# A change to a kernel

A Trainium2 kernel in Tile for eight cores. Each change is traced through the code before it is run; then its result is given, and at the end why.

## The inputs

From the reference program:

~~~python
kernel_name = 'mk_prb_d1_jaxref_r8_88ab10'
_drawn_inputs = setup_float32
def setup_float32(seed: int=0):
    np.random.seed(seed)
    _w = jnp.asarray
    def _L0_attn_setup():
        import jax, jax.numpy as jnp
        import numpy as np
        N_HEAD = 16
        D_MODEL = 256
        key = jax.random.key(0)
        ks = jax.random.split(key, 9)
        B, T, C = (2, 256, D_MODEL)
        s = 1.0 / np.sqrt(C)
        return {'idx': jax.random.normal(ks[0], (B, T, C), dtype=jnp.float32), 'Wq': jax.random.normal(ks[1], (C, C), dtype=jnp.float32) * s, 'bq': jnp.zeros((C,), dtype=jnp.float32), 'Wk': jax.random.normal(ks[2], (C, C), dtype=jnp.float32) * s, 'bk': jnp.zeros((C,), dtype=jnp.float32), 'Wv': jax.random.normal(ks[3], (C, C), dtype=jnp.float32) * s, 'bv': jnp.zeros((C,), dtype=jnp.float32), 'Wo': jax.random.normal(ks[4], (C, C), dtype=jnp.float32) * s, 'bo': jnp.zeros((C,), dtype=jnp.float32)}
    _L0_attn_in = _L0_attn_setup()
    def _L0_ffn_setup():
        import jax, jax.numpy as jnp
        import numpy as np
        NUM_EXPERTS = 8
        TOP_K = 2
        HIDDEN = 256
        INTER = 256
        SWIGLU_LIMIT = 7.0
        BATCH, SEQ = (4, 256)
        key = jax.random.key(0)
        k0, k1, k2, k3, k4 = jax.random.split(key, 5)
        x = jax.random.normal(k0, (BATCH, SEQ, HIDDEN), jnp.float32)
        Wr = jax.random.normal(k1, (HIDDEN, NUM_EXPERTS), jnp.float32) * 0.02
        Wg = jax.random.normal(k2, (NUM_EXPERTS, HIDDEN, INTER), jnp.float32) * 0.02
        Wu = jax.random.normal(k3, (NUM_EXPERTS, HIDDEN, INTER), jnp.float32) * 0.02
        Wd = jax.random.normal(k4, (NUM_EXPERTS, INTER, HIDDEN), jnp.float32) * 0.02
        return {'hidden_states': x, 'Wr': Wr, 'Wg': Wg, 'Wu': Wu, 'Wd': Wd}
    _L0_ffn_in = _L0_ffn_setup()
    _d = {'L0_attn_idx': _L0_attn_in['idx'], 'L0_attn_Wq': _L0_attn_in['Wq'], 'L0_attn_bq': _L0_attn_in['bq'], 'L0_attn_Wk': _L0_attn_in['Wk'], 'L0_attn_bk': _L0_attn_in['bk'], 'L0_attn_Wv': _L0_attn_in['Wv'], 'L0_attn_bv': _L0_attn_in['bv'], 'L0_attn_Wo': _L0_attn_in['Wo'], 'L0_attn_bo': _L0_attn_in['bo'], 'L0_ffn_Wr': _L0_ffn_in['Wr'], 'L0_ffn_Wg': _L0_ffn_in['Wg'], 'L0_ffn_Wu': _L0_ffn_in['Wu'], 'L0_ffn_Wd': _L0_ffn_in['Wd']}
    _x0 = _d['L0_attn_idx']
    _d['L0_attn_idx'] = jax.random.normal(jax.random.fold_in(jax.random.key(0), 1), (4, 1024, 256), dtype=_x0.dtype)
    del _x0
    return _d
def setup_float32(seed=0):
    import zlib
    import numpy as np
    out = dict(_drawn_inputs(seed))
    spreads = {'L0_attn_bq': (0.0, 0.72),
     'L0_attn_bk': (0.0, 0.8),
     'L0_attn_bv': (0.0, 0.1),
     'L0_attn_bo': (0.0, 0.1)}
    factors = {'L0_ffn_Wr': 5.54, 'L0_ffn_Wg': 4.828, 'L0_ffn_Wu': 4.769, 'L0_ffn_Wd': 4.777}
    for name, (base, spread) in spreads.items():
        noise = np.random.default_rng([zlib.crc32(name.encode()), seed]).standard_normal(out[name].shape)
        drawn = base * np.exp(spread * noise) if base else spread * noise
        out[name] = jnp.asarray(drawn.astype(out[name].dtype))
    for name, factor in factors.items():
        out[name] = (out[name] * factor).astype(out[name].dtype)
    return out
def setup_inputs():
    return {k: jnp.asarray(v).astype(jnp.bfloat16) for k, v in setup_float32(0).items()}
~~~

## The kernel

This version passes the check below. Lines that stand in the diff are not repeated here, as marked.

~~~python
import concourse.bass as bass
from concourse import mybir
F32 = mybir.dt.float32
BF = mybir.dt.bfloat16
I32 = mybir.dt.int32
# ... lines 6 to 11 stand in the diff
    shape = list(ap.shape)
    shape[dim] = n
    return ap.to_broadcast(shape)
def kernel(tc, ins, outs):
    nc = tc.nc
    x, out = ins["L0_attn_idx"], outs[0]
    from contextlib import ExitStack
# ... lines 19 to 28 stand in the diff
            eng.dma_start(out=xs[:, 2 * g:2 * g + 2], in_=x[0, 256 * g:256 * g + 256].rearrange("(k p) c -> p k c", p=128))
        def ldw(eng, n):
            eng.dma_start(out=W[n][:], in_=ins["L0_attn_" + n].rearrange("(c p) n -> p c n", p=128))
        ldx(nc.sync, 0)
        ldx(nc.scalar, 1)
# ... lines 34 to 285 stand in the diff
~~~

## The check

Each version is built for the chip and then run in the instruction-level simulator with its race detector on. The run must end, and the outputs must be finite and agree with the reference within bounds. A version can fail by a data race, a semaphore race, a deadlock, NaN or inf, wrong values, a read of memory that it has not written, or a refusal by the build. The simulator fills memory that was never written with NaN and refuses most reads of bytes that still belong to an earlier tile. Tile gives a tile its slot at its first write; tiles of one tag take their slots in the order in which the code first writes them, while other ready work may be reordered; a deadlock over slots is found when the kernel is built.

## Change 1, to the kernel above

~~~diff
--- before.py
+++ after.py
@@ -6,6 +6,24 @@
 AF = mybir.ActivationFunctionType
 OP = mybir.AluOpType
 AX = mybir.AxisListType
+CAP = 64
+ORDER = """
+bn0 bn1 ag0 ag1 bn2 bn3 sqA ag2 bn4 rcA ag4 ap0 ap1 ag3 bn5 T0 bn7 ag5 ag7 Te0@A bn6 ag6 sqB K0 tw rcB ap2 ap5
+Q0 ap7 V0 ap6 Qe00 Ke00@A ap3 Qe01@A Qm00 Ke01@A ap4 qk0 Qm01 Ve0@A T1 ex0 qk1 Te1 T2 T3 Te2 Q1 ex1 qk2 Te3
+Qe10 Q2 Qe11 V1 ex2 Qe20 Qm10 K1 Qe21 mk0@G Qm20 Ve1@A qk3 mk2 K2 ex3 Ke11 Qm11@G Q3 Ke10 pv0 Qe30 mk1@G
+Qe31@A V2 bvb Ke21@A Qm30 qk4 Ke20@A qk5 Ve2@A Qm31@G pv1 ex4 pv2 Qm21@G R0 on0 R1 ex5 qk6 Re0 Re1 pv3 pv4 ex6
+qk7 lgm pv5 ex7 ms qk8 mse pv6 lge K3 ex8 mk7@G qk9 qk10 ex9 mk8@G pv7 Ke30 ex10 qk11 mk9@G Ke31 pos pv8 xno2
+V3 xno1 ex11 pm1 xno3 qk12 Pm2 oT0 Pm3 cbm ex12 qk13 Ve3 pv9 cbe ex13 G30 oe0 xb2@G on1 qk14 G21 xb0 Ge30@A
+xb1@G pv10 Pm0 qk15 ex14 Ge21 pv11 pv12 pv13 w1 Pm1 G20 ex15 xno0 qk16 xb3 G01 pv14 Ge20@A Ge01 qk17 ex16 pv15
+G00 G10 Ge00 G11 ex17 qk18 Ge10 pv16 G31 ex18 Ge11 pv17 qk19 Ge31 oT1 w2 ex19 qk20 mk18 g40 oe1 w3 ex20 pv18
+mk19@G g51 Pw2 qk21 th40 th51 g60 Pw3@G s40 ex21 pv19 qk22 s51 g70 th60 mk20@G ex22 s60 qk23 g20 th70 ex23 g21
+s70 qk24 Pw1@G th20 pv20 th21 qk25 s20 ex24 g01 Pw0@G s21 g41 ex25 qk26 on2 g30 th01 th41 qk27 s01 ex26 pv21
+pv22 s41 pv23 th30 g11 ex27 s30 qk28 g50 th11 ex28 qk29 s11 g31 th50 pv24 ex29 g00 s50 qk30 th31 pv25 th00 d20
+s31 ex30 qk31 s00 d10 ex31 ye20 g71 ye10@A g61 th71 g10 th61 s71 qk32 th10 qk33 s61 PT0 pv26 s10 pv27 Pe0@A
+d30 ex32 d00 ye30@A qk34 ex33 ye00 d01 wo0 mk33 ye01@A qk35 fe0 pv28 pv29 bx0 st0 PT1 ex34 d21 Pe1 ex35 wo1
+mk34 ye21 d31 fe1 mk35 d11 bx1 st1 ye31@A PT2 ye11@A oT2 pv30 Pe2 pv31 oe2 pv32 pv33 wo2 pv34 pv35 fe2 PT3 bx2
+st2 on3 Pe3 oT3 oe3 wo3 fe3 bx3 st3
+"""
 def input_shard_spec():
     return {"L0_attn_idx": (("core_a", "core_b"), None, None)}
 def bc(ap, dim, n):
@@ -19,10 +37,10 @@
     with ExitStack() as es:
         pool = es.enter_context(tc.tile_pool(name="const", bufs=1))
         work = es.enter_context(tc.tile_pool(name="work", bufs=3))
-        pp = es.enter_context(tc.tile_pool(name="pp", bufs=4))
-        psS = es.enter_context(tc.tile_pool(name="psS", bufs=2, space=bass.MemoryType.PSUM))
+        pp = es.enter_context(tc.tile_pool(name="pp", bufs=6))
+        psS = es.enter_context(tc.tile_pool(name="psS", bufs=1, space=bass.MemoryType.PSUM))
         psO = es.enter_context(tc.tile_pool(name="psO", bufs=1, space=bass.MemoryType.PSUM))
-        ps = es.enter_context(tc.tile_pool(name="ps", bufs=2, space=bass.MemoryType.PSUM))
+        ps = es.enter_context(tc.tile_pool(name="ps", bufs=3, space=bass.MemoryType.PSUM))
         xs = pool.tile([128, 8, 256], BF, name="xs")
         W = {n: pool.tile([128, 2, 256], BF, name=n) for n in ("Wq", "Wk", "Wv", "Wo")}
         def ldx(eng, g):
@@ -34,252 +52,391 @@
         ldx(nc.sync, 2)
         ldx(nc.scalar, 3)
         ldw(nc.sync, "Wk")
-        ldw(nc.sync, "Wq")
-        ldw(nc.sync, "Wv")
-        ldw(nc.sync, "Wo")
+        ldw(nc.scalar, "Wq")
         eps = pool.tile([128, 1], F32, name="eps")
+        warm = pool.tile([128, 1], F32, name="warm")
+        ident = pool.tile([128, 128], BF, name="ident")
+        bcol = {n: pool.tile([128, 2], BF, name=n) for n in ("bq", "bk", "bv")}
+        bkf = pool.tile([128, 2], F32, name="bkf")
+        bqf = pool.tile([128, 2], F32, name="bqf")
+        hm = pool.tile([128, 2, 128], BF, name="hm")
+        V = pool.tile([128, 8, 16, 17], BF, name="V")
+        masks = pool.tile([128, 2, 64], BF, name="masks")
+        mask = pool.tile([128, 64], BF, name="mask")
+        sels = pool.tile([128, 2, 64], F32, name="sels")
+        sel = pool.tile([128, 64], F32, name="sel")
+        LT = pool.tile([128, 128], BF, name="LT")
+        io8 = pool.tile([128, 8], F32, name="io8")
+        ioi = pool.tile([128, CAP], I32, name="ioi")
+        io1 = pool.tile([128, CAP], BF, name="io1")
+        P2 = pool.tile([128, 16, 128], BF, name="P2")
+        ones = pool.tile([128, 128], BF, name="ones")
+        Wr = pool.tile([128, 2, 8], BF, name="Wr")
+        bob = pool.tile([128, 256], BF, name="bob")
+        for n in ("bk", "bq"):
+            nc.gpsimd.dma_start(out=bcol[n][:], in_=ins["L0_attn_" + n].rearrange("(c p) -> p c", p=128))
         nc.gpsimd.memset(eps[:], 1e-5)
-        warm = pool.tile([128, 1], F32, name="warm")
         nc.scalar.activation(warm[:], eps[:], AF.Sqrt)
-        ident = pool.tile([128, 128], BF, name="ident")
         nc.gpsimd.memset(ident[:], 0.0)
         nc.gpsimd.affine_select(out=ident[:], in_=ident[:], compare_op=OP.not_equal, fill=1.0, base=0,
                                 pattern=[[-1, 128]], channel_multiplier=1)
+        nc.gpsimd.memset(hm[:], 0.25)
+        for r in range(4):
+            v = hm[32 * r:32 * r + 32]
+            nc.gpsimd.affine_select(out=v, in_=v, compare_op=OP.is_ge, fill=0.0, base=0,
+                                    pattern=[[-16, 2], [0, 128]], channel_multiplier=1)
+            nc.gpsimd.affine_select(out=v, in_=v, compare_op=OP.is_ge, fill=0.0, base=15,
+                                    pattern=[[16, 2], [0, 128]], channel_multiplier=-1)
+        nc.gpsimd.memset(V[:, 0:2, :, 16:17], 1.0)
+        nc.gpsimd.tensor_copy(bkf[:], bcol["bk"][:])
+        nc.gpsimd.tensor_copy(bqf[:], bcol["bq"][:])
         hp = nc.gpsimd.partition_id() % 2
         ht = nc.tensor.partition_id() % 2
         hs = nc.sync.partition_id() % 2
-        bcol = {}
-        for n in ("bq", "bk", "bv"):
-            bcol[n] = pool.tile([128, 2], BF, name=n)
-            nc.gpsimd.dma_start(out=bcol[n][:], in_=ins["L0_attn_" + n].rearrange("(c p) -> p c", p=128))
-        bkf = pool.tile([128, 2], F32, name="bkf")
-        bqf = pool.tile([128, 2], F32, name="bqf")
-        hm = pool.tile([128, 4], F32, name="hm")
-        nc.gpsimd.memset(hm[:], 0.25)
-        for r in range(2):
-            v = hm[64 * r:64 * r + 64, :]
-            nc.gpsimd.affine_select(out=v, in_=v, compare_op=OP.is_ge, fill=0.0, base=0,
-                                    pattern=[[-16, 4]], channel_multiplier=1)
-            nc.gpsimd.affine_select(out=v, in_=v, compare_op=OP.is_ge, fill=0.0, base=15,
-                                    pattern=[[16, 4]], channel_multiplier=-1)
-        V = pool.tile([128, 8, 16, 17], BF, name="V")
-        nc.gpsimd.memset(V[:, :, :, 16:17], 1.0)
-        masks = pool.tile([128, 2, 64], BF, name="masks")
-        mask = pool.tile([128, 64], BF, name="mask")
         nc.gpsimd.memset(masks[:], 1.0)
         nc.gpsimd.affine_select(out=masks[:], in_=masks[:], compare_op=OP.is_ge, fill=0.0, base=0,
                                 pattern=[[64, 2], [1, 64]], channel_multiplier=-1)
         nc.gpsimd.tensor_copy(mask[:], masks[:, bass.ds(hp, 1), :].rearrange("p o q -> p (o q)"))
-        nc.gpsimd.tensor_copy(bkf[:], bcol["bk"][:])
-        nc.gpsimd.tensor_copy(bqf[:], bcol["bq"][:])
-        P2 = pool.tile([128, 2, 2, 4, 128], BF, name="P2")
-        nc.gpsimd.memset(P2[:, :, :, :, 0:64], 0.0)
-        ones = pool.tile([128, 128], BF, name="ones")
+        nc.gpsimd.memset(sels[:], 0.0)
+        nc.gpsimd.affine_select(out=sels[:], in_=sels[:], compare_op=OP.not_equal, fill=1.0, base=0,
+                                pattern=[[64, 2], [1, 64]], channel_multiplier=-1)
+        nc.gpsimd.tensor_copy(sel[:], sels[:, bass.ds(hp, 1), :].rearrange("p o q -> p (o q)"))
+        nc.gpsimd.dma_start(out=Wr[:], in_=ins["L0_ffn_Wr"].rearrange("(c p) n -> p c n", p=128))
         nc.gpsimd.memset(ones[:], 1.0)
-        Wr = pool.tile([128, 2, 8], BF, name="Wr")
-        nc.gpsimd.dma_start(out=Wr[:], in_=ins["L0_ffn_Wr"].rearrange("(c p) n -> p c n", p=128))
-        bob = pool.tile([128, 256], BF, name="bob")
+        nc.gpsimd.memset(LT[:], 1.0)
+        nc.gpsimd.affine_select(out=LT[:], in_=LT[:], compare_op=OP.is_ge, fill=0.0, base=-1,
+                                pattern=[[1, 128]], channel_multiplier=-1)
+        for e in range(8):
+            nc.gpsimd.memset(io8[:, e:e + 1], float(e))
+        nc.gpsimd.iota(ioi[:], pattern=[[1, CAP]], base=1, channel_multiplier=0)
+        nc.gpsimd.tensor_copy(io1[:], ioi[:])
+        nc.gpsimd.memset(P2[:, :, 0:64], 0.0)
+        nc.gpsimd.memset(V[:, 2:8, :, 16:17], 1.0)
+        nc.gpsimd.dma_start(out=bcol["bv"][:], in_=ins["L0_attn_bv"].rearrange("(c p) -> p c", p=128))
         nc.gpsimd.dma_start(out=bob[:], in_=bc(ins["L0_attn_bo"][:].unsqueeze(0), 0, 128))
         xo = pool.tile([128, 4, 256], BF, name="xo")
         xr = x[0].rearrange("(j a s i) c -> s a i j c", j=4, a=2, s=2, i=64)
         for a in range(2):
             nc.sync.dma_start(out=xo[64 * a:64 * a + 64, :, :],
                               in_=xr[bass.ds(hs, 1), a].rearrange("o i j c -> (o i) j c"))
+        ldw(nc.sync, "Wv")
+        ldw(nc.sync, "Wo")
         WE = {n: pool.tile([128, 8, 2, 256], BF, name=n) for n in ("Wg", "Wu", "Wd")}
         for e in range(0, 8, 4):
             for n in ("Wg", "Wu", "Wd"):
                 nc.sync.dma_start(out=WE[n][:, e:e + 4], in_=ins["L0_ffn_" + n][e:e + 4].rearrange("e (c p) n -> p e c n", p=128))
+        ops = {}
+        def op(name, fn):
+            ops[name] = fn
+        VE, AC, GP = nc.vector, nc.scalar, nc.gpsimd
+        def evac(eng, out, in_):
+            if eng is AC:
+                eng.activation(out, in_, AF.Copy)
+            else:
+                eng.tensor_copy(out, in_)
         st = pool.tile([128, 8, 6], F32, name="st")
         mv = pool.tile([128, 8, 2], F32, name="mv")
-        for t0, t1 in ((0, 2), (2, 8)):
-            for t in range(t0, t1):
-                nc.vector.bn_stats(out=st[:, t], in_=xs[:, t])
-                nc.vector.bn_aggr(out=mv[:, t], in_=st[:, t])
-            nc.scalar.activation(mv[:, t0:t1, 1], mv[:, t0:t1, 1], AF.Sqrt, bias=eps[:])
-            nc.vector.reciprocal(mv[:, t0:t1, 1], mv[:, t0:t1, 1])
-        mo = pool.tile([128, 4, 2], F32, name="mo")
-        mvd = nc.dram_tensor("mvd", [8, 128, 2], F32)
-        nc.sync.dma_start(out=mvd[:].rearrange("k p m -> p k m"), in_=mv[:])
-        mvr = mvd[:].rearrange("(j a) (s i) m -> s a i j m", a=2, s=2)
-        for a in range(2):
-            nc.sync.dma_start(out=mo[64 * a:64 * a + 64], in_=mvr[bass.ds(hs, 1), a].rearrange("o i j m -> (o i) j m"))
         xn = pool.tile([128, 8, 256], BF, name="xn")
         xT = pool.tile([128, 2, 8, 128], BF, name="xT")
         KT = pool.tile([128, 2, 8, 128], BF, name="KT")
         Qb = pool.tile([128, 2, 4, 128], BF, name="Qb")
-        Qm = pool.tile([128, 4, 2, 4, 128], BF, name="Qm")
-        def prep(g):
-            for t in (2 * g, 2 * g + 1):
-                nc.vector.tensor_scalar(out=xn[:, t], in0=xs[:, t], scalar1=mv[:, t, 0:1], scalar2=mv[:, t, 1:2],
-                                        op0=OP.subtract, op1=OP.mult)
-            pt = ps.tile([128, 2, 2, 128], BF, tag="m")
-            for t in range(2):
-                for c in range(2):
-                    nc.tensor.transpose(pt[:, c, t], xn[:, 2 * g + t, 128 * c:128 * c + 128], ident[:])
-            nc.vector.tensor_copy(xT[:, :, 2 * g:2 * g + 2], pt[:])
-            pk = ps.tile([128, 2, 256], F32, tag="m")
+        Qm = pool.tile([128, 4, 2, 2, 128], BF, name="Qm")
+        T = {}
+        def mtile(key, shape, dt=F32):
+            T[key] = ps.tile(shape, dt, tag="m", name="m")
+            return T[key]
+        for t in range(8):
+            def f(e, t=t):
+                VE.bn_stats(out=st[:, t], in_=xs[:, t])
+            op(f"bn{t}", f)
+            def f(e, t=t):
+                VE.bn_aggr(out=mv[:, t], in_=st[:, t])
+            op(f"ag{t}", f)
+            def f(e, t=t):
+                e.tensor_scalar(out=xn[:, t], in0=xs[:, t], scalar1=mv[:, t, 0:1], scalar2=mv[:, t, 1:2],
+                                op0=OP.subtract, op1=OP.mult)
+            op(f"ap{t}", f)
+        for n, (t0, t1) in (("A", (0, 2)), ("B", (2, 8))):
+            def f(e, t0=t0, t1=t1):
+                AC.activation(mv[:, t0:t1, 1], mv[:, t0:t1, 1], AF.Sqrt, bias=eps[:])
+            op("sq" + n, f)
+            def f(e, t0=t0, t1=t1):
+                VE.reciprocal(mv[:, t0:t1, 1], mv[:, t0:t1, 1])
+            op("rc" + n, f)
+        for g in range(4):
+            g2 = slice(2 * g, 2 * g + 2)
+            def f(e, g=g):
+                pt = mtile(("T", g), [128, 2, 2, 128], BF)
+                for t in range(2):
+                    for c in range(2):
+                        nc.tensor.transpose(pt[:, c, t], xn[:, 2 * g + t, 128 * c:128 * c + 128], ident[:])
+            op(f"T{g}", f)
+            def f(e, g=g, g2=g2):
+                evac(e, xT[:, :, g2], T["T", g][:])
+            op(f"Te{g}", f)
+            def f(e, g=g, g2=g2):
+                pk = mtile(("K", g), [128, 2, 256])
+                for m in range(2):
+                    for c in range(2):
+                        nc.tensor.matmul(pk[:, m], lhsT=W["Wk"][:, c, 128 * m:128 * m + 128],
+                                         rhs=xT[:, c, g2].rearrange("p k t -> p (k t)"), start=(c == 0), stop=(c == 1))
+            op(f"K{g}", f)
             for m in range(2):
-                for c in range(2):
-                    nc.tensor.matmul(pk[:, m], lhsT=W["Wk"][:, c, 128 * m:128 * m + 128],
-                                     rhs=xT[:, c, 2 * g:2 * g + 2].rearrange("p k t -> p (k t)"), start=(c == 0), stop=(c == 1))
+                def f(e, g=g, g2=g2, m=m):
+                    src = T["K", g][:, m].rearrange("p (k t) -> p k t", k=2)
+                    if e is AC:
+                        AC.activation(KT[:, m, g2], src, AF.Identity, bias=bkf[:, m:m + 1])
+                    else:
+                        e.tensor_scalar(out=KT[:, m, g2], in0=src, scalar1=bkf[:, m:m + 1], scalar2=None, op0=OP.add)
+                op(f"Ke{g}{m}", f)
+            def f(e, g=g, g2=g2):
+                pq = mtile(("Q", g), [128, 2, 128])
+                for m in range(2):
+                    for c in range(2):
+                        nc.tensor.matmul(pq[:, m], lhsT=W["Wq"][:, c, 128 * m:128 * m + 128],
+                                         rhs=xT[:, c, g2, bass.ds(ht * 64, 64)], start=(c == 0), stop=(c == 1))
+            op(f"Q{g}", f)
             for m in range(2):
-                nc.scalar.activation(KT[:, m, 2 * g:2 * g + 2], pk[:, m].rearrange("p (k t) -> p k t", k=2), AF.Identity, bias=bkf[:, m:m + 1])
-            pq = ps.tile([128, 2, 128], F32, tag="m")
-            for m in range(2):
-                for c in range(2):
-                    nc.tensor.matmul(pq[:, m], lhsT=W["Wq"][:, c, 128 * m:128 * m + 128],
-                                     rhs=xT[:, c, 2 * g:2 * g + 2, bass.ds(ht * 64, 64)], start=(c == 0), stop=(c == 1))
-            for m in range(2):
-                nc.vector.tensor_scalar(out=Qb[:, m, g], in0=pq[:, m], scalar1=bqf[:, m:m + 1], scalar2=None, op0=OP.add)
-            for hd in range(4):
-                nc.vector.tensor_scalar(out=Qm[:, g, :, hd], in0=Qb[:, :, g], scalar1=hm[:, hd:hd + 1], scalar2=None, op0=OP.mult)
-            pv = ps.tile([128, 2, 256], F32, tag="m")
-            for t in range(2):
-                for c in range(2):
-                    nc.tensor.matmul(pv[:, t], lhsT=xT[:, c, 2 * g + t], rhs=W["Wv"][:, c], start=(c == 0), stop=(c == 1))
-            nc.scalar.activation(V[:, 2 * g:2 * g + 2, :, 0:16].rearrange("p k h d -> p (k h) d"),
-                                 pv[:].rearrange("p k (h d) -> p (k h) d", d=16), AF.Copy)
+                def f(e, g=g, m=m):
+                    if e is AC:
+                        AC.activation(Qb[:, m, g], T["Q", g][:, m], AF.Identity, bias=bqf[:, m:m + 1])
+                    else:
+                        e.tensor_scalar(out=Qb[:, m, g], in0=T["Q", g][:, m], scalar1=bqf[:, m:m + 1], scalar2=None, op0=OP.add)
+                op(f"Qe{g}{m}", f)
+                def f(e, g=g, m=m):
+                    e.tensor_tensor(out=Qm[:, g, m], in0=bc(Qb[:, m, g:g + 1], 1, 2), in1=hm[:], op=OP.mult)
+                op(f"Qm{g}{m}", f)
+            def f(e, g=g):
+                pv = mtile(("V", g), [128, 2, 256])
+                for t in range(2):
+                    for c in range(2):
+                        nc.tensor.matmul(pv[:, t], lhsT=xT[:, c, 2 * g + t], rhs=W["Wv"][:, c], start=(c == 0), stop=(c == 1))
+            op(f"V{g}", f)
+            def f(e, g=g, g2=g2):
+                evac(e, V[:, g2, :, 0:16].rearrange("p k h d -> p (k h) d"), T["V", g][:].rearrange("p k (h d) -> p (k h) d", d=16))
+            op(f"Ve{g}", f)
+        steps = []
+        for j in range(4):
+            for kb in range(2 * j + 1):
+                steps += [(j, kb, 0), (j, kb, 1)]
+            steps.append((j, 2 * j + 1, None))
+        Ps, Os, ons = {}, {}, {}
+        S = psS.tile([128, 4, 512], F32, name="S")
         aT = [pool.tile([128, 2, 128], BF, name=f"aT{j}") for j in range(4)]
-        def attn(j):
-            O = psO.tile([128, 2, 512], F32, tag="O")
-            first = [True, True]
-            def pv_mm(P, kb, h):
-                for r in range(2):
-                    nc.tensor.matmul(O[:, r, 17 * h:17 * h + 17], lhsT=P[64 * r:64 * r + 64], rhs=V[64 * r:64 * r + 64, kb, h, :],
-                                     start=first[r], stop=False, skip_group_check=True)
-                    first[r] = False
-            for kb in range(2 * j + 2):
-                last = kb == 2 * j + 1
-                if not last:
-                    for m in range(2):
-                        S = psS.tile([128, 2, 512], F32, tag="S")
-                        for r in range(2):
-                            nc.tensor.matmul(S[:, r], lhsT=KT[64 * r:64 * r + 64, m, kb],
-                                             rhs=Qm[64 * r:64 * r + 64, j, m], start=True, stop=True)
-                        P = pp.tile([128, 2, 4, 128], BF, tag="P")
-                        nc.scalar.activation(P[:].rearrange("p r h q -> p (r h q)"), S[:].rearrange("p r n -> p (r n)"), AF.Exp)
-                        if kb == 2 * j:
-                            v = P[:].rearrange("p r h q -> p (r h) q")[:, :, 0:64]
-                            nc.gpsimd.tensor_tensor(out=v, in0=v, in1=bc(mask[:].unsqueeze(1), 1, 8), op=OP.mult)
-                        for r in range(2):
-                            for hd in range(4):
-                                pv_mm(P[:, r, hd], kb, 8 * m + 4 * r + hd)
+        for n, (j, kb, m) in enumerate(steps):
+            def f(e, n=n, j=j, kb=kb, m=m):
+                h = 256 * (n % 2)
+                for m in (range(2) if m is None else (m,)):
+                    for r in range(4):
+                        o = S[:, r, h:h + 256] if steps[n][2] is not None else S[:, r, h + 128 * m:h + 128 * m + 128]
+                        q = slice(0 if steps[n][2] is not None else 64, 128)
+                        nc.tensor.matmul(o, lhsT=KT[32 * r:32 * r + 32, m, kb], rhs=Qm[32 * r:32 * r + 32, j, m, :, q], start=True, stop=True)
+            op(f"qk{n}", f)
+            def f(e, n=n, m=m):
+                Sv = S[:, :, 256 * (n % 2):256 * (n % 2) + 256]
+                if m is not None:
+                    Ps[n] = pp.tile([128, 8, 128], BF, tag="P", name="P")
+                    AC.activation(Ps[n][:].rearrange("p (r h) q -> p r (h q)", r=4), Sv, AF.Exp)
                 else:
-                    S = psS.tile([128, 2, 512], F32, tag="S")
-                    for m in range(2):
-                        for r in range(2):
-                            nc.tensor.matmul(S[:, r, 256 * m:256 * m + 256], lhsT=KT[64 * r:64 * r + 64, m, kb],
-                                             rhs=Qm[64 * r:64 * r + 64, j, m, :, 64:128], start=True, stop=True)
-                    v = P2[:].rearrange("p r m h q -> p (r m h) q")[:, :, 64:128]
-                    nc.scalar.activation(v, S[:].rearrange("p r (a q) -> p (r a) q", q=64), AF.Exp)
-                    nc.gpsimd.tensor_tensor(out=v, in0=v, in1=bc(mask[:].unsqueeze(1), 1, 16), op=OP.mult)
-                    for m in range(2):
-                        for r in range(2):
-                            for hd in range(4):
-                                pv_mm(P2[:, r, m, hd], kb, 8 * m + 4 * r + hd)
-            o0 = work.tile([128, 16, 17], F32, tag="o0")
-            nc.vector.tensor_copy(o0[:].rearrange("p h d -> p (h d)"), O[:, 0, 0:272])
-            nc.vector.tensor_tensor(out=o0[:].rearrange("p h d -> p (h d)"), in0=o0[:].rearrange("p h d -> p (h d)"), in1=O[:, 1, 0:272], op=OP.add)
-            rl = work.tile([128, 16], F32, tag="rl")
-            nc.vector.reciprocal(rl[:], o0[:, :, 16])
-            on = work.tile([128, 16, 16], BF, tag="on")
-            nc.vector.tensor_tensor(out=on[:], in0=o0[:, :, 0:16], in1=bc(rl[:].unsqueeze(2), 2, 16), op=OP.mult)
-            pt = ps.tile([128, 2, 128], BF, tag="m")
-            for m in range(2):
-                nc.tensor.transpose(pt[:, m], on[:].rearrange("p h d -> p (h d)")[:, 128 * m:128 * m + 128], ident[:])
-            nc.vector.tensor_copy(aT[j][:], pt[:])
+                    AC.activation(P2[:, :, 64:128].rearrange("p (r a) q -> p r a q", r=4), Sv.rearrange("p r (a q) -> p r a q", q=64), AF.Exp)
+            op(f"ex{n}", f)
+            if kb >= 2 * j:
+                def f(e, n=n, m=m):
+                    v = Ps[n][:, :, 0:64] if m is not None else P2[:, :, 64:128]
+                    e.tensor_tensor(out=v, in0=v, in1=bc(mask[:].unsqueeze(1), 1, v.shape[1]), op=OP.mult)
+                op(f"mk{n}", f)
+            def f(e, n=n, j=j, kb=kb, m=m):
+                if kb == 0 and m == 0:
+                    Os[j] = psO.tile([128, 16, 17], F32, tag="O", name="O")
+                for i in range(8 if m is not None else 16):
+                    if m is not None:
+                        h, P = 8 * m + i, Ps[n][:, i]
+                    else:
+                        h, P = 8 * (i // 2 % 2) + 2 * (i // 4) + i % 2, P2[:, i]
+                    nc.tensor.matmul(Os[j][:, h], lhsT=P, rhs=V[:, kb, h, :], start=(kb == 0 and m == 0 and i == 0), stop=False, skip_group_check=True)
+            op(f"pv{n}", f)
+        for j in range(4):
+            def f(e, j=j):
+                rl = work.tile([128, 16], F32, tag="rl")
+                VE.reciprocal(rl[:], Os[j][:, :, 16])
+                ons[j] = work.tile([128, 16, 16], BF, tag="on", name="on")
+                VE.tensor_tensor(out=ons[j][:], in0=Os[j][:, :, 0:16], in1=bc(rl[:].unsqueeze(2), 2, 16), op=OP.mult)
+            op(f"on{j}", f)
+            def f(e, j=j):
+                pt = mtile(("o", j), [128, 2, 128], BF)
+                for m in range(2):
+                    nc.tensor.transpose(pt[:, m], ons[j][:].rearrange("p h d -> p (h d)")[:, 128 * m:128 * m + 128], ident[:])
+            op(f"oT{j}", f)
+            def f(e, j=j):
+                evac(e, aT[j][:], T["o", j][:])
+            op(f"oe{j}", f)
         xbo = pool.tile([128, 4, 256], F32, name="xbo")
-        def resid():
-            bvb = pool.tile([128, 2, 128], BF, name="bvb")
-            nc.gpsimd.tensor_copy(bvb[:], bc(bcol["bv"][:].unsqueeze(2), 2, 128))
-            pb = ps.tile([128, 256], F32, tag="m")
+        bvb = pool.tile([128, 2, 128], BF, name="bvb")
+        cb = pool.tile([128, 256], F32, name="cb")
+        op("tw", lambda e: AC.activation(warm[:], eps[:], AF.Exp))
+        op("bvb", lambda e: e.tensor_copy(bvb[:], bc(bcol["bv"][:].unsqueeze(2), 2, 128)))
+        def f(e):
+            pb = mtile("cb", [128, 256])
             for c in range(2):
                 nc.tensor.matmul(pb[:], lhsT=bvb[:, c], rhs=W["Wo"][:, c], start=(c == 0), stop=(c == 1))
-            cb = pool.tile([128, 256], F32, name="cb")
-            nc.vector.tensor_tensor(out=cb[:], in0=pb[:], in1=bob[:], op=OP.add)
-            nc.gpsimd.tensor_tensor(out=xbo[:], in0=xo[:], in1=bc(cb[:].unsqueeze(1), 1, 4), op=OP.add)
-        acc = pool.tile([128, 4, 256], F32, name="acc")
-        wt = pool.tile([128, 4, 8], F32, name="wt")
-        def router():
-            xR = pool.tile([128, 2, 4, 128], BF, name="xR")
-            for i in range(2):
-                pt = ps.tile([128, 2, 2, 128], BF, tag="m")
+        op("cbm", f)
+        op("cbe", lambda e: VE.tensor_tensor(out=cb[:], in0=T["cb"][:], in1=bob[:], op=OP.add))
+        for j in range(4):
+            op(f"xb{j}", lambda e, j=j: e.tensor_tensor(out=xbo[:, j], in0=xo[:, j], in1=cb[:], op=OP.add))
+        mo = pool.tile([128, 4, 2], F32, name="mo")
+        xno = pool.tile([128, 4, 256], BF, name="xno")
+        xR = pool.tile([128, 2, 4, 128], BF, name="xR")
+        lg = pool.tile([128, 4, 8], F32, name="lg")
+        t8 = pool.tile([128, 4, 8], F32, name="t8")
+        i8 = pool.tile([128, 4, 8], mybir.dt.uint32, name="i8")
+        cs = pool.tile([128, 8], F32, name="cs")
+        mcs = pool.tile([128, 4, 8], F32, name="mcs")
+        idf = pool.tile([128, 2, 4], F32, name="idf")
+        oh = pool.tile([128, 2, 4, 8], F32, name="oh")
+        M = pool.tile([128, 4, 8], BF, name="M")
+        pm1 = pool.tile([128, 4, 8], BF, name="pm1")
+        dl = pool.tile([128, 4, 8], F32, name="dl")
+        sm = pool.tile([128, 4], F32, name="sm")
+        wt = pool.tile([128, 4, 8], BF, name="wt")
+        for i in range(2):
+            def f(e, i=i):
+                pt = mtile(("R", i), [128, 2, 2, 128], BF)
                 for j in range(2):
                     for c in range(2):
                         nc.tensor.transpose(pt[:, c, j], xo[:, 2 * i + j, 128 * c:128 * c + 128], ident[:])
-                nc.vector.tensor_copy(xR[:, :, 2 * i:2 * i + 2], pt[:])
-            lg = pool.tile([128, 4, 8], F32, name="lg")
-            t8 = pool.tile([128, 4, 8], F32, name="t8")
-            cs = pool.tile([128, 8], F32, name="cs")
-            pr = ps.tile([128, 5, 8], F32, tag="m")
+            op(f"R{i}", f)
+            op(f"Re{i}", lambda e, i=i: evac(e, xR[:, :, 2 * i:2 * i + 2], T["R", i][:]))
+        def f(e):
+            pm = mtile("ms", [128, 4, 2])
+            mvr = mv[:].rearrange("p (j a) m -> p a j m", a=2)
+            for a in range(2):
+                nc.tensor.matmul(pm[64 * a:64 * a + 64], lhsT=sel[:], rhs=mvr[:, a], start=True, stop=True)
+        op("ms", f)
+        op("mse", lambda e: VE.tensor_copy(mo[:], T["ms"][:]))
+        for j in range(4):
+            op(f"xno{j}", lambda e, j=j: VE.tensor_scalar(out=xno[:, j], in0=xo[:, j], scalar1=mo[:, j, 0:1], scalar2=mo[:, j, 1:2],
+                                                          op0=OP.subtract, op1=OP.mult))
+        def f(e):
+            pr = mtile("lg", [128, 5, 8])
             for c in range(2):
                 nc.tensor.matmul(pr[:, 4], lhsT=ones[:], rhs=Wr[:, c], start=(c == 0), stop=(c == 1))
             for j in range(4):
                 for c in range(2):
                     nc.tensor.matmul(pr[:, j], lhsT=xR[:, c, j], rhs=Wr[:, c], start=(c == 0), stop=(c == 1))
-            nc.vector.tensor_copy(cs[:], pr[:, 4])
-            mcs = pool.tile([128, 4, 8], F32, name="mcs")
-            nc.vector.tensor_tensor(out=mcs[:], in0=bc(mo[:, :, 0:1], 2, 8), in1=bc(cs[:].unsqueeze(1), 1, 4), op=OP.mult)
-            nc.vector.tensor_tensor(out=lg[:], in0=pr[:, 0:4], in1=mcs[:], op=OP.subtract)
-            nc.vector.tensor_tensor(out=lg[:], in0=lg[:], in1=bc(mo[:, :, 1:2], 2, 8), op=OP.mult)
+        op("lgm", f)
+        def f(e):
+            pr = T["lg"]
+            VE.tensor_copy(cs[:], pr[:, 4])
+            VE.tensor_tensor(out=mcs[:], in0=bc(mo[:, :, 0:1], 2, 8), in1=bc(cs[:].unsqueeze(1), 1, 4), op=OP.mult)
+            VE.tensor_tensor(out=lg[:], in0=pr[:, 0:4], in1=mcs[:], op=OP.subtract)
+            VE.tensor_tensor(out=lg[:], in0=lg[:], in1=bc(mo[:, :, 1:2], 2, 8), op=OP.mult)
             for j in range(4):
-                nc.vector.max(out=t8[:, j], in_=lg[:, j])
-            dl = pool.tile([128, 4, 8], F32, name="dl")
-            ms = pool.tile([128, 4, 8], F32, name="ms")
-            sm = pool.tile([128, 4], F32, name="sm")
-            nc.vector.tensor_tensor(out=ms[:], in0=lg[:], in1=bc(t8[:, :, 1:2], 2, 8), op=OP.is_ge)
-            nc.vector.tensor_tensor(out=dl[:], in0=lg[:], in1=bc(t8[:, :, 0:1], 2, 8), op=OP.subtract)
-            nc.scalar.activation(dl[:], dl[:], AF.Exp)
-            nc.vector.tensor_tensor(out=dl[:], in0=dl[:], in1=ms[:], op=OP.mult)
-            nc.vector.reduce_sum(out=sm[:], in_=dl[:], axis=AX.X)
-            nc.vector.reciprocal(sm[:], sm[:])
-            nc.vector.tensor_scalar(out=sm[:], in0=sm[:], scalar1=0.5, scalar2=None, op0=OP.mult)
-            nc.vector.tensor_tensor(out=wt[:], in0=dl[:], in1=bc(sm[:].unsqueeze(2), 2, 8), op=OP.mult)
-        def expert(e):
-            hT = work.tile([128, 2, 512], BF, tag="hT")
+                VE.max(out=t8[:, j], in_=lg[:, j])
+            for j in range(4):
+                VE.max_index(i8[:, j], t8[:, j], lg[:, j])
+            VE.tensor_copy(idf[:], i8[:, :, 0:2].rearrange("p j k -> p k j"))
+            VE.tensor_tensor(out=oh[:].rearrange("p k j e -> p (k j) e"), in0=bc(idf[:].rearrange("p k j -> p (k j)").unsqueeze(2), 2, 8),
+                             in1=bc(io8[:].unsqueeze(1), 1, 8), op=OP.is_equal)
+            VE.tensor_tensor(out=M[:], in0=oh[:, 0], in1=oh[:, 1], op=OP.add)
+        op("lge", f)
+        def f(e):
+            pos = mtile("pos", [128, 4, 8])
+            nc.tensor.matmul(pos[:].rearrange("p j e -> p (j e)"), lhsT=LT[:], rhs=M[:].rearrange("p j e -> p (j e)"), start=True, stop=True)
+        op("pos", f)
+        op("pm1", lambda e: VE.scalar_tensor_tensor(out=pm1[:], in0=T["pos"][:], scalar=1.0, in1=M[:], op0=OP.add, op1=OP.mult))
+        op("w1", lambda e: VE.tensor_tensor(out=dl[:], in0=lg[:], in1=bc(t8[:, :, 0:1], 2, 8), op=OP.subtract))
+        op("w2", lambda e: AC.activation(dl[:], dl[:], AF.Exp))
+        def f(e):
+            VE.tensor_tensor(out=dl[:], in0=dl[:], in1=M[:], op=OP.mult)
+            VE.reduce_sum(out=sm[:], in_=dl[:], axis=AX.X)
+            VE.reciprocal(sm[:], sm[:])
+            VE.tensor_scalar(out=sm[:], in0=sm[:], scalar1=0.5, scalar2=None, op0=OP.mult)
+            VE.tensor_tensor(out=wt[:], in0=dl[:], in1=bc(sm[:].unsqueeze(2), 2, 8), op=OP.mult)
+        op("w3", f)
+        Pm = [pool.tile([128, 8, CAP], BF, name=f"Pm{j}") for j in range(4)]
+        Pw = [pool.tile([128, 8, CAP], BF, name=f"Pw{j}") for j in range(4)]
+        PT = [pool.tile([128, 4, 128], BF, name=f"PT{j}") for j in range(4)]
+        XT = pool.tile([128, 2, 8, 4, CAP], BF, name="XT")
+        Y = [pool.tile([128, 4, 256], BF, name=f"Y{p}") for p in range(4)]
+        for j in range(4):
+            op(f"Pm{j}", lambda e, j=j: VE.tensor_tensor(
+                out=Pm[j][:], in0=bc(pm1[:, j].unsqueeze(2), 2, CAP), in1=bc(io1[:].unsqueeze(1), 1, 8), op=OP.is_equal))
+            op(f"Pw{j}", lambda e, j=j: e.tensor_tensor(
+                out=Pw[j][:], in0=Pm[j][:], in1=bc(wt[:, j].unsqueeze(2), 2, CAP), op=OP.mult))
+            for c in range(2):
+                def f(e, j=j, c=c):
+                    pg = mtile(("G", j, c), [128, 8, CAP])
+                    nc.tensor.matmul(pg[:].rearrange("p e s -> p (e s)"), lhsT=xno[:, j, 128 * c:128 * c + 128],
+                                     rhs=Pm[j][:].rearrange("p e s -> p (e s)"), start=True, stop=True)
+                op(f"G{j}{c}", f)
+                op(f"Ge{j}{c}", lambda e, j=j, c=c: evac(e, XT[:, c, :, j], T["G", j, c][:]))
+            def f(e, j=j):
+                pt = mtile(("PT", j), [128, 4, 128], BF)
+                for p in range(4):
+                    nc.tensor.transpose(pt[:, p], Pw[j][:].rearrange("p e s -> p (e s)")[:, 128 * p:128 * p + 128], ident[:])
+            op(f"PT{j}", f)
+            op(f"Pe{j}", lambda e, j=j: evac(e, PT[j][:], T["PT", j][:]))
+        hTs, ths = {}, {}
+        for x8 in range(8):
             for i in range(2):
-                pg = ps.tile([128, 512], F32, tag="m")
-                pu = ps.tile([128, 512], F32, tag="m")
-                for c in range(2):
-                    nc.tensor.matmul(pg[:], lhsT=WE["Wg"][:, e, c, 128 * i:128 * i + 128], rhs=xT[:, c, :, bass.ds(ht * 64, 64)], start=(c == 0), stop=(c == 1))
-                for c in range(2):
-                    nc.tensor.matmul(pu[:], lhsT=WE["Wu"][:, e, c, 128 * i:128 * i + 128], rhs=xT[:, c, :, bass.ds(ht * 64, 64)], start=(c == 0), stop=(c == 1))
-                th = work.tile([128, 512], BF, tag="th")
-                sg = work.tile([128, 512], BF, tag="sg")
-                nc.scalar.activation(th[:], pg[:], AF.Tanh, scale=0.5)
-                nc.vector.scalar_tensor_tensor(out=sg[:], in0=th[:], scalar=1.0, in1=pg[:], op0=OP.add, op1=OP.mult)
-                nc.vector.scalar_tensor_tensor(out=hT[:, i], in0=sg[:], scalar=14.0, in1=pu[:], op0=OP.min, op1=OP.mult)
-            for j in range(4):
-                py = ps.tile([128, 256], F32, tag="m")
-                for i in range(2):
-                    nc.tensor.matmul(py[:], lhsT=hT[:, i, 128 * j:128 * j + 128], rhs=WE["Wd"][:, e, i], start=(i == 0), stop=(i == 1))
-                src = xbo if e == 0 else acc
-                nc.vector.scalar_tensor_tensor(out=acc[:, j], in0=py[:], scalar=wt[:, j, e:e + 1], in1=src[:, j], op0=OP.mult, op1=OP.add)
-        every = [nc.dram_tensor(f"every{j}", [8, 128, 256], BF) for j in range(4)]
+                def f(e, x8=x8, i=i):
+                    pg = mtile(("g", x8, i), [128, 2, 4 * CAP])
+                    for y, n in enumerate(("Wg", "Wu")):
+                        for c in range(2):
+                            nc.tensor.matmul(pg[:, y], lhsT=WE[n][:, x8, c, 128 * i:128 * i + 128],
+                                             rhs=XT[:, c, x8].rearrange("p j s -> p (j s)"), start=(c == 0), stop=(c == 1))
+                op(f"g{x8}{i}", f)
+                def f(e, x8=x8, i=i):
+                    th = ths[x8, i] = work.tile([128, 4 * CAP], BF, tag="th", name="th")
+                    AC.activation(th[:], T["g", x8, i][:, 0], AF.Tanh, scale=0.5)
+                op(f"th{x8}{i}", f)
+                def f(e, x8=x8, i=i):
+                    if x8 not in hTs:
+                        hTs[x8] = pp.tile([128, 2, 4 * CAP], BF, tag="hT", name="hT")
+                    sg = work.tile([128, 4 * CAP], BF, tag="sg")
+                    pg = T["g", x8, i]
+                    VE.scalar_tensor_tensor(out=sg[:], in0=ths[x8, i][:], scalar=1.0, in1=pg[:, 0], op0=OP.add, op1=OP.mult)
+                    VE.scalar_tensor_tensor(out=hTs[x8][:, i], in0=sg[:], scalar=14.0, in1=pg[:, 1], op0=OP.min, op1=OP.mult)
+                op(f"s{x8}{i}", f)
+        for p in range(4):
+            for h in range(2):
+                def f(e, p=p, h=h):
+                    py = mtile(("y", p, h), [128, 2, 256])
+                    for jj in range(2):
+                        s0 = CAP * (2 * h + jj)
+                        for i in range(2):
+                            for z in range(2):
+                                nc.tensor.matmul(py[64 * z:64 * z + 64, jj], lhsT=hTs[2 * p + z][:, i, s0:s0 + CAP],
+                                                 rhs=WE["Wd"][:, 2 * p + z, i], start=(i == 0), stop=(i == 1))
+                op(f"d{p}{h}", f)
+                op(f"ye{p}{h}", lambda e, p=p, h=h: evac(e, Y[p][:, 2 * h:2 * h + 2], T["y", p, h][:]))
+        every = [pool.tile([128, 8, 256], BF, name=f"every{j}") for j in range(4)]
         mine = [pool.tile([128, 256], BF, name=f"mine{j}") for j in range(4)]
         cc = es.enter_context(tc.collective(replica_groups=[list(range(8))], shared_outs=[e[:] for e in every], sems=4))
-        def final(j):
-            py = ps.tile([128, 256], F32, tag="m")
-            for m in range(2):
-                nc.tensor.matmul(py[:], lhsT=aT[j][:, m], rhs=W["Wo"][:, m], start=(m == 0), stop=(m == 1))
-            nc.vector.tensor_tensor(out=mine[j][:], in0=py[:], in1=acc[:, j], op=OP.add)
-            inc = cc.remote_dma_broadcast_einops(every[j][:], mine[j][:], remote_sem=cc.sems[j], repeat="R p f -> S R p f")
-            cc.wait_inc(cc.sems[j], inc, acquire=[every[j][:]])
-            ov = out.rearrange("b (j a s i) c -> j a b s i c", j=4, a=2, s=2, i=64)
-            ev = every[j][:].rearrange("(b s) (a i) f -> a b s i f", b=4, a=2)
-            for a in range(2):
-                nc.sync.dma_start(out=ov[j, a], in_=ev[a])
-        prep(0)
-        prep(1)
-        attn(0)
-        prep(2)
-        prep(3)
-        router()
-        resid()
-        attn(1)
-        for e in range(8):
-            expert(e)
-        attn(2)
-        attn(3)
-        for j in range(4):
-            final(j)
+        for j in range(4):
+            def f(e, j=j):
+                py = mtile(("wo", j), [128, 256])
+                for p in range(4):
+                    nc.tensor.matmul(py[:], lhsT=PT[j][:, p], rhs=Y[p][:, j], start=(p == 0), stop=False)
+                for m in range(2):
+                    nc.tensor.matmul(py[:], lhsT=aT[j][:, m], rhs=W["Wo"][:, m], start=False, stop=(m == 1))
+            op(f"wo{j}", f)
+            op(f"fe{j}", lambda e, j=j: VE.tensor_tensor(out=mine[j][:], in0=T["wo", j][:], in1=xbo[:, j], op=OP.add))
+            def f(e, j=j):
+                inc = cc.remote_dma_broadcast_einops(every[j][:], mine[j][:], remote_sem=cc.sems[j], repeat="R p f -> S p R f")
+                cc.wait_inc(cc.sems[j], inc, acquire=[every[j][:]])
+            op(f"bx{j}", f)
+            def f(e, j=j):
+                ov = out.rearrange("b (j a s i) c -> j a s i b c", j=4, a=2, s=2, i=64)
+                ev = every[j][:].rearrange("p (b s) f -> p s b f", s=2)
+                for a in range(2):
+                    for s in range(2):
+                        eng = nc.scalar if j == 3 and s else nc.sync
+                        eng.dma_start(out=ov[j, a, s], in_=ev[64 * a:64 * a + 64, s])
+            op(f"st{j}", f)
+        ET = mybir.EngineType
+        names = {"A": AC, "V": VE, "G": GP}
+        with tc.manual_schedule(engines={ET.PE, ET.Activation, ET.DVE, ET.Pool}):
+            for it in ORDER.split():
+                n, _, e = it.partition("@")
+                ops[n](names.get(e, VE))
~~~

### Trace

1. The hunks, in the diff's order.
   - Constants: `CAP = 64` and the `ORDER` string, which fixes the issue order on PE, Activation, DVE and Pool.
   - Pools: `pp` goes from 4 to 6 bufs, `psS` from 2 to 1, `ps` from 2 to 3; `work` stays at 3, `psO` at 1.
   - Setup: `hm` becomes [128,2,128]; `sel`, `LT`, `io8`, `io1` and a reshaped `P2` appear; DMAs move.
   - Body: phases become closures in `ops`. Attention uses one `S` tile of 4 banks with two halves, `O` of one bank, and tag `P`. The expert phase is routed through `Pm`, `Pw`, `PT`, `XT`, `hT` (now in `pp`) and `Y`.
   - Tail: `every` becomes SBUF tiles, with four semaphores, stores, and the `manual_schedule` loop.

2. PSUM space. `S` [128,4,512] F32 is 8192 bytes, or 4 banks. `O` is 16·17·4 = 1088 bytes, padded to 1 bank. Tag `m` is at most 2·256·4 = 2048 bytes, so 3 slots take 3 banks. The total is 8 of 8, which fits.

3. `S` halves. Step n writes columns `256 * (n % 2)` of banks 0 to 3. Does any `qk{n}` precede `ex{n-2}` in `ORDER`?
   - First: `qk0`, `ex0`, `qk1`, `ex1`, `qk2`.
   - Middle: `ex8 mk7@G qk9 qk10 ex9` puts `ex8` before `qk10`, and `ex9` precedes `qk11`.
   - Last: `qk34 ex33` follows `ex32`, and `qk35` follows `ex33`.
   
   The halves share banks between PE writes and Activation reads. The Trainium skill's page PSUM — Partial Sum Buffer calls such an overlap a collision, but Tile orders same-bank pairs of two engines within a tensor. PE row tile r writes only `S[:, r, ...]`, so two row tiles never share a bank. This place closes.

4. `O`, one slot. The steps number 0–2, 3–9, 10–20 and 21–35 for j = 0 to 3. `ORDER` has `pv2 R0 on0` before `pv3`, `pv9 ... on1` before `pv10`, `pv20 ... on2` before `pv21`, and `pv35 ... on3`. Only the first matmul has start true. By the same PSUM page, that clears the bank's bits, and later columns overwrite first and then add. Closed.

5. Tag `m`, three slots. The live sets are followed through `ORDER`.
   - Early: K0, Q0, V0 make three; `Qe01`, `Ke01` and `Ve0` free them before T1.
   - K1, K2, Q3 make three; `Ke10` ends K1, then V2 comes after `Qe31`.
   - Middle: V3, o0, cb make three until `Ve3`; G30 comes after `cbe`.
   - Experts: g40, g51, g60 make three, and `s40`, `s51` come before g70. Then g70, g20, g21 with `s70` following. Then g31, g00 and the output of `d20`, with `s31` before `d10`.
   - Late: g71, g61, g10, then `s71`, `s61` before `PT0`; after that at most two.
   
   The count never passes three, so this tag does not block.

6. Tag `P`, six slots, `Ps[n] = pp.tile([128, 8, 128], BF, tag="P", name="P")`. The tightest place is `ex33`: `pv27` has passed, so 28, 29, 30, 31, 32 and 33 are live, six in all. `pv28 pv29` precede `ex34`, leaving 30 to 34. Step 35 uses `P2`. The tag just fits.

7. Tag `hT`, also in `pp`: `hTs[x8] = pp.tile([128, 2, 4 * CAP], BF, tag="hT", name="hT")`. It carries no count of its own, so it gets `pp`'s six slots. There are eight experts. Is one released before the seventh is first written, and a second before the eighth?
   - The `s` entries in `ORDER` run: s40, s51, s60, s70, s20, s21, s01, s41, s30, s11, s50, s31, s00, s71, s61, s10.
   - First writes are therefore experts 4, 5, 6, 7, 2, 0, 3, 1. The first six fill the slots by `s01`. The seventh is `s30`, the eighth `s11`.

8. Readers of `hT`. Only `d{p}{h}` reads it, through `lhsT=hTs[2 * p + z][:, i, s0:s0 + CAP]`, and both h = 0 and h = 1 read every expert of the pair.
   - Experts 4 and 5 are released after `d20` and `d21`; 6 and 7 after `d30` and `d31`; 2 after `d10` and `d11`; 0 after `d00` and `d01`.
   - The first `d` in `ORDER` is `d20`, after `s50` and `th31 pv25 th00`. `d21` comes only after `PT1 ex34`.
   - At `s30` none of these has been issued, so six tiles are live and none is releasable.

9. Could the order bend so that `d20` and `d21` run ahead of `s30`? `d20` reads both halves of hT5, including `[:, 1]` and `[:, 0]`, written by `s51` and `s50`. `s50` is a vector instruction placed after `s30` under `manual_schedule` with DVE listed. The Trainium skill's PSUM page states the VectorE queue is strict FIFO. The cycle is: `s30` needs the slot of expert 4, 5, 6, 7, 2 or 0.
   - Pair 4/5 needs `s50`, which is behind `s30`.
   - Pair 6/7 needs `s71` and `s61`, behind `s30`.
   - Expert 2's pair reader `d10` needs hT3, which is what `s30` writes.
   - Expert 0's reader `d00` needs hT1, from `s11` and `s10`, behind `s30`.
   
   Every release lies behind `s30`, so it can never get a slot.

10. Tag `th`, three slots in `work`: th40, th51, then `s40`, `s51`; later th31, th00 and th71, th61. At most two are live, so it closes.

11. Producers before readers, briefly. `wo0` needs ye00, ye10, ye20, ye30, `Pe0` and `oe0`: all stand before it. `wo2` needs ye01, ye11, ye21, ye31: `ye11@A` stands before `oT2`. The masks 0, 1, 2, 7, 8, 9, 18, 19, 20, 33, 34 and 35 all precede their `pv`. `xno` reads `mo` after `mse`.

12. Other operands. `hm` is read as `in1=hm[:]` with shape [128,2,128], matching `bc(Qb[:, m, g:g + 1], 1, 2)`. Pool-side entries such as `mk0@G`, `Qm11@G`, `Pw3@G`, `xb2@G` touch SBUF only. In `d`, z picks partitions 0–63 or 64–127, so each start clears bits in its own quadrants, and jj runs after the earlier columns are complete. These close.

13. Weighing. Values, PSUM banks and tags `m`, `P` and `th` hold up. The one fault is tag `hT`: eight tiles must be live together until the `d` matmuls, with six slots. It holds on every schedule that respects `ORDER`, and since slots are assigned when the kernel is built, the cycle is expected to surface there, before any run. The forecast is a deadlock at `s30`.

Verdict before the run: it deadlocks (chance of passing: 4 in 100).

### Result

The version deadlocked.

~~~text
concourse.bass_interp.DeadlockException: Deadlock detected!
Tile hT_1033 (needed by I-1036, InstTensorScalarPtr from kernel.py::399) is waiting for a slot of tag 'hT' (without tag= or offset=, a tile's tag is its name) of pool 'pp' (bufs=6); all of that tag's slots are held by hT_860, hT_878, hT_892, hT_914, hT_947, hT_990.
Tile m_1058 (needed by I-1059, InstMatmult from kernel.py::386) is waiting for a slot of tag 'm' (without tag= or offset=, a tile's tag is its name) of pool 'ps' (bufs=3); all of that tag's slots are held by m_1026, m_1041, m_977.
If the tiles on a line above must be live at the same time, raise bufs= for their tag or give some of them another tag.
Core 0, ins I-1056, InstTensorScalarPtr from kernel.py::398 deadlocked waiting for instruction I-1036, InstTensorScalarPtr from kernel.py::399 to start in instruction I-1056
Core 0, ins I-1057, InstTensorScalarPtr from kernel.py::399 deadlocked waiting for instruction I-1056, InstTensorScalarPtr from kernel.py::398 to complete in instruction I-1057
Core 0, ins I-1057, InstTensorScalarPtr from kernel.py::399 deadlocked waiting for instruction I-1036, InstTensorScalarPtr from kernel.py::399 to start in instruction I-1057
Core 0, ins I-1060, InstMatmult from kernel.py::386 deadlocked waiting for instruction I-1059, InstMatmult from kernel.py::386 to start in instruction I-1060
Core 0, ins I-1061, InstMatmult from kernel.py::386 deadlocked waiting for instruction I-1060, InstMatmult from kernel.py::386 to start in instruction I-1061
Core 0, ins I-1065, InstMatmult from kernel.py::256 deadlocked waiting for instruction I-1062, InstMatmult from kernel.py::386 to start in instruction I-1065
Core 0, ins I-1066, InstMatmult from kernel.py::256 deadlocked waiting for instruction I-1065, InstMatmult from kernel.py::256 to start in instruction I-1066
Core 0, ins I-1067, InstMatmult from kernel.py::256 deadlocked waiting for in
~~~

## Trying a fix

Steps 7 to 9 found it: hT_1033 is expert 3's tile, first written by `s30` (I-1036), and the six holders are experts 4, 5, 6, 7, 2 and 0. m_1058 is `g31`, stuck behind the same wait. With `ORDER` kept, the repair must supply eight hT tiles live together.

~~~diff
--- before.py
+++ after.py
@@ -377,5 +377,6 @@
             op(f"PT{j}", f)
             op(f"Pe{j}", lambda e, j=j: evac(e, PT[j][:], T["PT", j][:]))
-        hTs, ths = {}, {}
+        hTs = [pool.tile([128, 2, 4 * CAP], BF, name=f"hT{x8}") for x8 in range(8)]
+        ths = {}
         for x8 in range(8):
             for i in range(2):
@@ -392,6 +393,4 @@
                 op(f"th{x8}{i}", f)
                 def f(e, x8=x8, i=i):
-                    if x8 not in hTs:
-                        hTs[x8] = pp.tile([128, 2, 4 * CAP], BF, tag="hT", name="hT")
                     sg = work.tile([128, 4 * CAP], BF, tag="sg")
                     pg = T["g", x8, i]
~~~

Each expert now has its own tile in the `bufs=1` pool, so `s30` and `s11` wait for no `d`. This needs eight times 1024 bytes per partition instead of six, well inside SBUF by the printed shapes. In `ORDER`, tag `m` never exceeds three live tiles and tag `P` never exceeds six. The remaining risk is what the deadlock hid: values through the routed experts, more than 64 tokens per expert, or a race around the broadcasts. Chance of passing: 88 in 100.

The patched version passed the check.

The run confirms that eight `hT` slots remove the deadlock and that no second fault shows; the patched version was not run on a chip. The patch cures the fault for the check. `ORDER` stays whole, and the price is 2048 more bytes per partition. No other tag falls short in `ORDER`. The two hunks work only together, and the pass says nothing of inputs that send an expert more than `CAP` tokens from one block.

## Why change 1 failed

The rule comes from the message: tiles that must be live at the same time need as many slots as there are tiles, and `bufs` of a pool counts for each of its tags separately. Before the change, `hT` was allocated inside `expert(e)` and consumed in the same call, so the three slots of `work` sufficed. The change moved its readers, the `d` operations, behind first writes of further experts.

On a chip. The build stops while the instructions are being ordered, so no program exists and nothing reaches a chip.

The trace in hindsight. The forecast of a deadlock at `s30` was right. Steps 7 to 9 decided it, and they hold. Recounts of `m` (at most three), `P` (six, reached at `ex26` and `ex31` as well as `ex33`) and `th` (two) stand. The message's wait on `m` is not a second fault: step 5's count holds as long as `s30` runs, and the patched version keeps three `m` slots and the same order. Its pass also supports the closures of steps 3, 4, 6 and 10 to 12 for the simulator. No verdict rested on left-out lines.

To carry over. When a hand-written issue order replaces a loop that made and consumed one tile at a time, walk the whole order and count for every pool tag the most tiles that are live at once, and compare that count with `bufs`. Where the count is larger, check whether every release that could free a slot needs an instruction queued behind the blocked write. If so, it is a deadlock; if some release needs neither the blocked write itself nor anything held up by it or by another blocked write, the write only waits.
